# A change to a kernel

A Trainium2 kernel in raw Bass. Each change is traced through the code before it is run; then its result is given, and at the end why.

## The kernel

This version passes the check below. Parts that the changes do not touch are left out, as marked.

~~~python
import numpy as np
T, D = 2048, 512
P = 128
CH = 512
NCH = T // CH
TT = CH // P
KT = D // P
NS = 16
R = 64
F0 = 2048
M0 = F0 // P
HALF = M0 // 2
I1 = 1024
M1 = I1 // P
E, TOPK, CAP, FE = 64, 8, 128, 192
FH = FE // 2
ROW = D + E + 1
# ... lines 18 to 23 stand in the diff
    v = i[:, None] & i[None, :]
    odd = np.zeros((n, n), np.int64)
# ... lines 26 to 28 left out
H4 = hadamard(4).astype(int)
def build(nc, a):
# ... lines 31 to 35 left out
    ds = bass.ds
    top = ExitStack()
    sem = lambda n: top.enter_context(nc.semaphore(n))
    def wait(eng, s, v):
        if not (isinstance(v, int) and v <= 0):
            eng.wait_ge(s, v)
    def sb(ctx, name, shape, dt=fp32):
        return ctx.enter_context(nc.sbuf_tensor(name, shape, dt))
    def chunk(tensor, c):
        return tensor[ds(c * CH, CH), :].rearrange("(t p) d -> p t d", p=P)
    acc = [a["acc0"], a["acc1"]]
    class Norm:
        def __init__(self, n):
            self.bn = sem(n + "_bn")
            self.mv = sem(n + "_mv")
            self.ve = sem(n + "_ve")
            self.rs = sem(n + "_rs")
            self.xn = sem(n + "_xn")
            self.tp = sem(n + "_tp")
            self.xT = sem(n + "_xT")
            self.lo = sem(n + "_lo")
    with top:
        S_const = sem("constants_ready")
# ... lines 59 to 67 left out
        def norm_stats(dve, n, c, src):
# ... lines 69 to 71 left out
            dve.wait_ge(S_const, 1)
# ... lines 73 to 76 left out
        def norm_rstd(pool, n, c):
            pool.wait_ge(S_const, 1)
            pool.wait_ge(n.mv, c + 1)
            nc.gpsimd.tensor_tensor(ve[:, :], mv[:, :, 1], eps[:, :], ALU.add).then_inc(n.ve, 1)
            pool.wait_ge(n.ve, c + 1)
            nc.gpsimd.tensor_tensor(rs[:, :], ve[:, :], neghalf[:, :], ALU.pow).then_inc(n.rs, 1)
        def normalize(n, t, dst, src):
            return nc.vector.tensor_scalar(dst, src[:, t, :], mv[:, t, 0:1], rs[:, t:t + 1],
# ... lines 85 to 92 stand in the diff
            sel = sb(A, "sel", [P, 2 * NS], f32r)
            self32 = sb(A, "self32", [P, 2 * NS])
            vec = sb(A, "vec", [P, 3 * KT + 3 * M0])
            b_dt, dpar, su_ug = vec[:, 0:KT], vec[:, KT:2 * KT], vec[:, 2 * KT:3 * KT]
# ... lines 97 to 100 left out
            cs = sb(A, "cs", [P, M0])
            state = sb(A, "state", [P, KT, NS])
            xin = sb(A, "xin", [P, TT, D])
# ... lines 104 to 107 left out
            dA = [sb(A, f"dA{i}", [P, KT, CH]) for i in range(2)]
            bx = [sb(A, f"bx{i}", [P, KT, CH]) for i in range(2)]
            dtr = xnt[0:R, 0, :]
# ... lines 111 to 127 stand in the diff
            S_sp = sem("sp_sum"); S_dl = sem("delta_ready"); S_u = sem("u_ready"); S_yi = sem("y_init")
            S_bb = sem("b_bcast"); S_cb = sem("c_bcast"); S_dA = sem("dA_ready"); S_bm = sem("bx_made")
# ... lines 130 to 159 stand in the diff
                                     (an[:, :, :], a["A_log"].rearrange("(k p) n -> p k n", p=P)),
                                     (had[:, :, :], a["had"].rearrange("p (s q) -> p s q", s=2)),
# ... lines 162 to 187 stand in the diff
                        pe.wait_ge(n.xn, 4 * c + t + 1)
# ... lines 189 to 212 stand in the diff
                        nc.tensor.matmul(PB[n % 2][:, :], sel[:, n:n + 1].to_broadcast([P, P]), xdr[:, :],
                                         start=True, stop=True).then_inc(S_bb, 1)
# ... lines 215 to 220 stand in the diff
                        for t in range(TT):
                            for k in range(KT):
                                last = nc.tensor.transpose(PF[t][:, k * P:(k + 1) * P], y[:, k, t * P:(t + 1) * P], ident[:, :])
                            last.then_inc(S_yT, 1)
                        for t in range(TT):
                            transposes(n2, c, t, HB[t])
# ... lines 227 to 282 stand in the diff
                    def evac(n, c, t, b, dst):
# ... lines 284 to 306 stand in the diff
                        last.then_inc(S_yi, 1)
                    def decay(c, n):
                        wait(act, S_sc, NS * c + n - 1)
                        for k in range(KT):
                            last = nc.scalar.activation(dA[n % 2][:, k, :], dl[:, k, :], ACT.Exp, scale=an[:, k, n:n + 1])
# ... lines 312 to 355 stand in the diff
                        head(c, f)
                        act.wait_ge(S_dl, c + 1)
# ... lines 358 to 365 stand in the diff
                    def norm(n, c, src):
                        norm_stats(dve, n, c, src)
                        dve.wait_ge(n.rs, c + 1)
                        for t in range(TT):
# ... lines 370 to 401 stand in the diff
                        if n == 0:
                            dve.wait_ge(S_u, c + 1)
                        nc.vector.tensor_tensor(b[:, :, :], u[:, :, :], PB[n % 2][:, :].unsqueeze(1).to_broadcast([P, KT, CH]),
                                                ALU.mult).then_inc(S_bm, 1)
                        dve.wait_ge(S_dA, i + 1)
                        dve.wait_ge(S_bm, i + 1)
                        for k in range(KT):
# ... lines 409 to 415 stand in the diff
                        dve.wait_ge(S_sv, i + 1)
                        nc.vector.tensor_tensor(b[:, :, :], b[:, :, :], PC[n % 2][:, :].unsqueeze(1).to_broadcast([P, KT, CH]),
                                                ALU.mult).then_inc(S_cm, 1)
                    def tail(c):
                        wait(dve, S_x2, 16 * c)
                        for t in range(TT):
                            dve.wait_ge(S_yT, 4 * c + t + 1)
                            nc.vector.tensor_tensor(x1[:, t, :], xin[:, t, :], PF[t][:, :], ALU.add).then_inc(S_x1, 1)
# ... lines 424 to 429 stand in the diff
                            dve.wait_ge(S_th, M0 * c + j + 1)
                            nc.vector.scalar_tensor_tensor(out=th[:, j % 2, :], in0=th[:, j % 2, :], scalar=1.0, in1=g[:, :],
# ... lines 432 to 447 stand in the diff
                    dve.wait_ge(S_w, 16 * 9)
                    dve.wait_ge(S_an, 1)
                    nc.vector.tensor_scalar(an[:, :, :], an[:, :, :], -1.0, None, ALU.mult).then_inc(S_an, 1)
                    nc.vector.tensor_scalar(gsh[:, :], wsg, 0.5 / D ** 0.5, None, ALU.mult).then_inc(S_cs, 1)
                    nc.vector.tensor_tensor(cs[:, :], wsg, wsu, ALU.mult).then_inc(S_cs, 1)
                    dve.wait_ge(S_cs, 2)
                    nc.vector.tensor_tensor(cs[:, :], cs[:, :], su_dp, ALU.mult).then_inc(S_cs, 1)
# ... lines 455 to 473 stand in the diff
                    def add(c, n):
                        i = NS * c + n
                        pool.wait_ge(S_cm, i + 1)
                        wait(pool, S_ya, i)
# ... lines 478 to 511 stand in the diff
            wz = sb(B, "wz", [P, 2, KT, I1], f32r)
            wo = sb(B, "wo", [P, 2, M1, D], f32r)
# ... lines 514 to 516 left out
            before = sb(B, "before", [P, P], bf16)
# ... lines 518 to 525 left out
            xT = sb(B, "xT", [P, 2, KT, CH], f32r)
# ... lines 527 to 538 left out
            S_w = sem("b_weights"); S_big = [sem("b_big0"), sem("b_big1")]; S_sm = sem("b_small")
            S_fm = sem("fold_mm"); S_fh = sem("fold_hi"); S_fl = sem("fold_lo"); S_wh = sem("weight_hi"); S_wl = sem("weight_lo")
            S_xb = sem("xb_in"); S_xr = sem("xr_in"); S_zm = sem("z_mm"); S_xm = sem("xc_mm"); S_tz = sem("z_tanh")
# ... lines 542 to 553 left out
            with nc.Block() as block:
# ... lines 555 to 664 left out
                def _(act):
                    def split_hi(c, t):
                        act.wait_ge(n3.tp, 4 * c + t + 1)
                        nc.scalar.activation(xT[:, 0, :, t * P:(t + 1) * P], BT[t % 2][:, :].rearrange("p (k q) -> p k q", k=KT),
                                             ACT.Copy).then_inc(n3.xT, 1)
# ... lines 670 to 709 left out
                def _(dve):
# ... lines 711 to 718 left out
                    def split_lo(c, t):
                        dve.wait_ge(n3.xT, 4 * c + t + 1)
                        hi = xT[:, 0, :, t * P:(t + 1) * P]
                        nc.vector.tensor_tensor(xT[:, 1, :, t * P:(t + 1) * P], BT[t % 2][:, :].rearrange("p (k q) -> p k q", k=KT),
                                                hi.bitcast(fp32), ALU.subtract).then_inc(n3.lo, 1)
# ... lines 724 to 861 left out
        C = ExitStack()
        with C:
# ... lines 864 to 872 left out
            tok = sb(C, "tok", [P, SLOTS], u32)
# ... lines 874 to 880 left out
            with nc.Block() as block:
# ... lines 882 to 900 left out
                def _(sp):
                    def load(q, i):
                        e = SLOTS * q + i
                        first = isinstance(q, int) and q == 0
# ... lines 905 to 917 left out
                def _(pe):
# ... lines 919 to 941 left out
                    def down(q, i):
# ... lines 943 to 962 left out
                def _(act):
# ... lines 964 to 973 left out
                    def down(q, i):
# ... lines 975 to 990 left out
                def _(dve):
                    def gated(q, i):
# ... lines 993 to 1026 left out
        with Dd:
# ... lines 1028 to 1031 left out
            with nc.Block() as block:
                @block.sync
                def _(sp):
                    for c in range(NCH):
                        sp.dma_start(pa[:, c], chunk(acc[0], c)).then_inc(S_ab[c], 16)
                        sp.dma_start(pb_[:, c], chunk(acc[1], c)).then_inc(S_ab[c], 16)
                    for c in range(NCH):
                        sp.wait_ge(S_s, c + 1)
                        sp.dma_start(chunk(a["out"][0], c), pa[:, c]).then_inc(S_out, 16)
                    sp.wait_ge(S_out, 16 * NCH)
                @block.vector
                def _(dve):
                    for c in range(NCH):
                        dve.wait_ge(S_ab[c], 32)
                        nc.vector.tensor_tensor(pa[:, c], pa[:, c], pb_[:, c], ALU.add).then_inc(S_s, 1)
def arrange(i):
# ... lines 1048 to 1064 left out
    m["ident"] = np.eye(P, dtype=np.float32)
    m["had"] = np.concatenate([h, -h], 1)
# ... lines 1067 to 1072 stand in the diff
    import concourse.bacc as bacc
    from concourse import mybir
    from concourse.bass_utils import run_bass_kernel_spmd
# ... lines 1076 to 1082 stand in the diff
    r = run_bass_kernel_spmd(nc, [{k + "_in": v for k, v in arrays.items()}], core_ids=[0])
    return r.results[0]["out"]
~~~

## The check

Each version is built for the chip and then run in the instruction-level simulator with its race detector on. The run must end, and the outputs must be finite and agree with the reference within bounds. A version can fail by a data race, a semaphore race, a deadlock, NaN or inf, wrong values, a read of memory that it has not written, or a refusal by the build. The simulator fills memory that was never written with NaN and refuses most reads of bytes that still belong to an earlier tile.

## Change 1, to the kernel above

~~~diff
--- before.py
+++ after.py
@@ -18,6 +18,7 @@
 NROWS = T + P
 FAR = 1.0e6
 EPS = 1e-5
+RING = 3
 SLOTS = 4
 def hadamard(n):
     i = np.arange(n)
@@ -85,8 +86,8 @@
                                            ALU.subtract, ALU.mult).then_inc(n.xn, 1)
         A = ExitStack()
         with A:
-            wug = sb(A, "wug", [P, KT, 2 * F0])
-            wdn = sb(A, "wdn", [P, M0, D])
+            wug = sb(A, "wug", [P, KT, 2 * F0], f32r)
+            ring = sb(A, "ring", [P, RING, 2 * D], f32r)
             had = sb(A, "had", [P, 2, P])
             wxp = sb(A, "wxp", [P, KT, P])
             wdt = sb(A, "wdt", [R, D])
@@ -111,17 +112,26 @@
             xdr = sb(A, "xdr", [P, CH], f32r)
             x1 = sb(A, "x1", [P, TT, D])
             wsdp = x1[:, TT - 1, :]
-            xn2T = sb(A, "xn2T", [P, KT, CH])
-            act8 = sb(A, "act8", [P, HALF, CH])
             th = sb(A, "th", [P, 2, CH])
-            raw = [act8[:, 4 * i:4 * i + 4, :] for i in range(2)]
+            with ExitStack() as prep_only:
+                raw_u = sb(prep_only, "raw_u", [P, 2, 4, 512])
+                raw_d = sb(prep_only, "raw_d", [P, 2, M0 * P])
+                staged = sb(prep_only, "staged", [P, 8, 512], f32r)
+            raw = [raw_u[:, i, :, :] for i in range(2)]
+            rawd, sums = raw_d[:, 0, :], raw_d[:, 1, :]
+            stage_u = [staged[:, i, :] for i in range(4)]
+            stage_d = [[staged[:, 4 + 2 * i + part, :] for part in range(2)] for i in range(2)]
+            xn2T = sb(A, "xn2T", [P, 2, KT, CH], f32r)
+            act8 = sb(A, "act8", [P, 2, HALF, CH], f32r)
             PB, PC, PF = bank[0:2], bank[2:4], bank[4:8]
             HB = [bank[0], bank[1], bank[2], bank[3]]
             n1, n2 = Norm("n1"), Norm("n2")
             S_x = sem("x_in"); S_w = sem("weights_in")
-            S_raw = [sem("raw_in0"), sem("raw_in1")]
-            S_wsc = sem("raw_scaled"); S_pmm = sem("prep_mm"); S_pev = sem("prep_ev")
-            S_bf = sem("butterfly"); S_bc = sem("butterfly_copied"); S_sel = sem("selectors")
+            S_raw = [sem("raw_in0"), sem("raw_in1")]; S_rawd = sem("raw_down_in")
+            S_wsc = sem("raw_scaled"); S_pmm = sem("prep_mm"); S_ph = sem("prep_hi"); S_pl = sem("prep_lo")
+            S_bf = sem("butterfly"); S_sel = sem("selectors")
+            S_su = [sem(f"up_stored{i}") for i in range(4)]; S_sd = [sem(f"down_stored{i}") for i in range(2)]
+            S_ring = [sem(f"ring_in{i}") for i in range(RING)]; S_dk = sem("down_block_used")
             S_an = sem("decay_rates"); S_cs = sem("scales_ready"); S_st0 = sem("state_zeroed")
             S_xd = sem("xdbl_mm"); S_hi = sem("xdbl_hi"); S_h2 = sem("xdbl_split"); S_dt = sem("dt_mm")
             S_abs = sem("sp_abs"); S_exp = sem("sp_exp"); S_ln = sem("sp_ln"); S_rel = sem("sp_relu")
@@ -130,30 +140,68 @@
             S_sc = sem("scanned"); S_sv = sem("state_saved"); S_cm = sem("h_weighted"); S_ya = sem("y_added")
             S_yT = sem("y_transposed"); S_x1 = sem("x1_made")
             S_g = sem("gate_mm"); S_up = sem("up_mm"); S_th = sem("tanh_done"); S_hg = sem("half_gated")
-            S_gt = sem("gated"); S_dm = sem("down_mm"); S_de = sem("down_added"); S_x2 = sem("x2_stored")
-            S_fill = sem("slots_filled"); S_z = sem("fill_tile")
-            fill = th[:, :, :].rearrange("p a b -> p (a b)")[:, 0:ROW]
-            ffn_steps = [("up", j) for j in range(HALF)] + [("down", 0)] + \
-                        [("up", j) for j in range(HALF, M0)] + [("down", 1)]
-            ffn_slots = [[s] for s in ffn_steps[:4]] + [[s] for s in ffn_steps[4:]] + [[], []]
-            GROUPS = 12
+            S_gt = sem("gated"); S_ah = sem("gated_hi"); S_al = sem("gated_lo")
+            S_dm = sem("down_mm"); S_de = sem("down_added"); S_x2 = sem("x2_stored")
+            S_fill = sem("slots_filled")
+            ups = lambda h: [[("up", HALF * h + j)] for j in range(HALF)]
+            downs = lambda h: [[("down", 4 * h + q), ("down", 4 * h + q + 1)] for q in (0, 2)]
+            ffn_slots = ups(0) + downs(0) + ups(1) + downs(1)
+            NSLOT = len(ffn_slots)
+            serves = [("up", j) for j in range(HALF)] + [("down", k) for k in range(HALF)] + \
+                     [("up", j) for j in range(HALF, M0)] + [("down", k) for k in range(HALF, M0)]
+            LOADS = len(serves)
+            per_chunk = [len(range(r, LOADS, RING)) for r in range(RING)]
+            load_of = {w: s for s, w in enumerate(serves)}
+            def ring_ready(pe, c, what):
+                s = load_of[what]
+                r = s % RING
+                pe.wait_ge(S_ring[r], 16 * (per_chunk[r] * c + s // RING + 1))
+                return ring[:, r, :]
+            kinds = ["u", "u", "d"] * 4
+            number_of = [kinds[:i].count(kinds[i]) for i in range(len(kinds))]
+            prep_slots = {2: 0} | {4 + n: n + 1 for n in range(len(kinds) - 1)}
             with nc.Block() as block:
                 @block.sync
                 def _(sp):
-                    def load_x(c):
-                        wait(sp, S_x1, 4 * c)
-                        sp.dma_start(xin[:, :, :], chunk(a["x"][0], c)).then_inc(S_x, 16)
-                    def raw_group(g):
-                        if g >= 2:
-                            sp.wait_ge(S_pmm, 4 * (g - 1))
-                        if g < 4:
-                            src = a["wdT"].rearrange("(m p) h -> p m h", p=P)[:, 4 * g:4 * g + 4, :]
+                    def load_raw(kind, g):
+                        if kind == "d":
+                            src = a["wdT"].rearrange("(m p) h -> p m h", p=P)[:, :, P * g:P * g + P]
+                            sp.dma_start(rawd.rearrange("p (m h) -> p m h", m=M0), src).then_inc(S_rawd, 16)
                         else:
-                            w = a["wgT"] if g < 8 else a["wuT"]
-                            b = g % 4
-                            src = w.rearrange("(k p) i -> p k i", p=P)[:, :, 512 * b:512 * b + 512]
-                        sp.dma_start(raw[g % 2], src).then_inc(S_raw[g % 2], 16)
-                    load_x(0)
+                            src = a["wgT" if g < 4 else "wuT"].rearrange("(k p) i -> p k i", p=P)[:, :, 512 * (g % 4):512 * (g % 4) + 512]
+                            sp.dma_start(raw[g % 2], src).then_inc(S_raw[g % 2], 16)
+                    def store_prep(i):
+                        g = number_of[i]
+                        for m in range(4):
+                            sp.wait_ge(S_pl, 4 * i + m + 1)
+                            if kinds[i] == "u":
+                                b = g % 4
+                                dst = a["w_up"].rearrange("(b j) p k w c -> b w k p j c", b=4)[b, g // 4, m]
+                                sp.dma_start(dst, stage_u[m].rearrange("p (j c) -> p j c", j=4).bitcast(fp32)).then_inc(S_su[m], 16)
+                            else:
+                                for part in range(2):
+                                    dst = a["w_down"].rearrange("(x m) p s (g c) -> m s g p x c", x=4, g=4)[m, part, g]
+                                    sp.dma_start(dst, stage_d[m % 2][part].rearrange("p (x c) -> p x c", x=4).bitcast(fp32)).then_inc(S_sd[m % 2], 16)
+                    def fill_slots(e, n):
+                        sp.dma_start(a["slots"][ds(e * P, n * P), :].rearrange("(e p) c -> p e c", p=P),
+                                     a["empty"].unsqueeze(1).to_broadcast([P, n, ROW])).then_inc(S_fill, 16)
+                    def zero_rows(c):
+                        sp.dma_start(chunk(acc[1], c), a["empty"][:, 0:D].unsqueeze(1).to_broadcast([P, TT, D])).then_inc(S_fill, 16)
+                    def load_ring(c, s, first=False):
+                        r = s % RING
+                        if not first:
+                            kind, j = serves[s - RING if s >= RING else max(range(r, LOADS, RING))]
+                            b = c if s >= RING else c - 1
+                            if kind == "up":
+                                sp.wait_ge(S_up, M0 * b + j + 1)
+                            elif j % HALF == HALF - 1:
+                                sp.wait_ge(S_dm, 8 * b + 4 * (j // HALF) + 4)
+                            else:
+                                sp.wait_ge(S_dk, 2 * (HALF - 1) * b + (HALF - 1) * (j // HALF) + j % HALF + 1)
+                        kind, j = serves[s]
+                        src = a["w_up"][j].rearrange("p k w c -> p (k w c)") if kind == "up" else a["w_down"][j].rearrange("p s h -> p (s h)")
+                        sp.dma_start(ring[:, r, :].bitcast(fp32), src).then_inc(S_ring[r], 16)
+                    sp.dma_start(xin[:, :, :], chunk(a["x"][0], 0)).then_inc(S_x, 16)
                     for dst, src in ((ident[:, :], a["ident"]), (wxp[:, :, 0:96], a["wxpT"].rearrange("(k p) e -> p k e", p=P)),
                                      (wxp[:, :, 96:P], a["wxpT"][:, 64:96].rearrange("(k p) e -> p k e", p=P)),
                                      (wdt[:, :], a["wdtT"]), (vec[:, :], a["vec"]),
@@ -162,26 +210,47 @@
                                      (self32[:, :], a["sel"]),
                                      (wsdp, a["ws_dp"].unsqueeze(0).to_broadcast([P, D]))):
                         sp.dma_start(dst, src).then_inc(S_w, 16)
-                    for g in range(GROUPS):
-                        raw_group(g)
-                    sp.wait_ge(S_z, 2)
-                    sp.dma_start(a["slots"].rearrange("(e p) c -> p e c", p=P),
-                                 fill.unsqueeze(1).to_broadcast([P, E, ROW])).then_inc(S_fill, 16)
+                    load_raw("u", 0); load_raw("d", 0); load_raw("u", 1)
                     for v in acc:
-                        sp.dma_start(v[T:NROWS, :], fill[:, 0:D]).then_inc(S_fill, 16)
-                    sp.dma_start(acc[1][0:T, :].rearrange("(t p) d -> p t d", p=P),
-                                 fill[:, 0:D].unsqueeze(1).to_broadcast([P, NCH * TT, D])).then_inc(S_fill, 16)
-                    load_x(1)
-                    with sp.Fori(1, NCH - 1) as c:
+                        sp.dma_start(v[T:NROWS, :], a["empty"][:, 0:D]).then_inc(S_fill, 16)
+                    for i, kind in enumerate(kinds):
+                        store_prep(i)
+                        g = number_of[i] + (2 if kind == "u" else 1)
+                        if g < kinds.count(kind):
+                            sp.wait_ge(S_pmm, 4 * i + 4)
+                            load_raw(kind, g)
+                    for s in S_su:
+                        sp.wait_ge(s, 16 * 8)
+                    for s in S_sd:
+                        sp.wait_ge(s, 16 * 16)
+                    for s in range(RING):
+                        load_ring(0, s, first=True)
+                    fill_slots(0, E // 4)
+                    zero_rows(0)
+                    sp.wait_ge(S_x1, 4)
+                    sp.dma_start(xin[:, :, :], chunk(a["x"][0], 1)).then_inc(S_x, 16)
+                    def iteration(c, following):
+                        for s in range(RING, LOADS):
+                            load_ring(c - 1, s)
+                            if s in (4, 7, 18, 21):
+                                fill_slots(c * (E // 4) + 4 * (4, 7, 18, 21).index(s), 4)
+                        zero_rows(c)
                         sp.wait_ge(S_de, 8 * c)
                         sp.dma_start(chunk(a["x2"], c - 1), x1[:, :, :]).then_inc(S_x2, 16)
-                        sp.wait_ge(S_x1, 4 * c + 4)
-                        sp.dma_start(xin[:, :, :], chunk(a["x"][0], c + 1)).then_inc(S_x, 16)
-                    for c in (NCH - 2, NCH - 1):
-                        sp.wait_ge(S_de, 8 * (c + 1))
-                        sp.dma_start(chunk(a["x2"], c), x1[:, :, :]).then_inc(S_x2, 16)
+                        for s in range(RING):
+                            load_ring(c, s)
+                        if following:
+                            sp.wait_ge(S_x1, 4 * c + 4)
+                            sp.dma_start(xin[:, :, :], chunk(a["x"][0], c + 1)).then_inc(S_x, 16)
+                    with sp.Fori(1, NCH - 1) as c:
+                        iteration(c, True)
+                    iteration(NCH - 1, False)
+                    for s in range(RING, LOADS):
+                        load_ring(NCH - 1, s)
+                    sp.wait_ge(S_de, 8 * NCH)
+                    sp.dma_start(chunk(a["x2"], NCH - 1), x1[:, :, :]).then_inc(S_x2, 16)
                     sp.wait_ge(S_x2, 16 * NCH)
-                    sp.wait_ge(S_fill, 64)
+                    sp.wait_ge(S_fill, 16 * (2 + 1 + 4 * (NCH - 1) + NCH))
                 @block.tensor
                 def _(pe):
                     def transposes(n, c, t, b):
@@ -189,24 +258,24 @@
                         for k in range(KT):
                             last = nc.tensor.transpose(b[:, k * P:(k + 1) * P], xnt[:, t % 2, k * P:(k + 1) * P], ident[:, :])
                         last.then_inc(n.tp, 1)
-                    def head(c, ffn):
+                    def head(c, side):
                         wait(pe, S_bm, NS * c)
                         wait(pe, S_cm, NS * c)
-                        wait(pe, n2.xT, 4 * c)
+                        wait(pe, n2.lo, 4 * c)
                         for t in range(TT):
                             transposes(n1, c, t, HB[t])
-                        ffn(0)
+                        side(0)
                         pe.wait_ge(n1.xT, 4 * c + 4)
                         for k in range(KT):
                             last = nc.tensor.matmul(HB[0][:, :], wxp[:, k, :], y[:, k, :], start=(k == 0), stop=(k == KT - 1))
                         last.then_inc(S_xd, 1)
-                        ffn(1)
+                        side(1)
                         pe.wait_ge(S_h2, c + 1)
                         for k in range(KT):
                             nc.tensor.matmul(HB[(k + 1) % 4][:, :], wdt[:, k * P:(k + 1) * P], dtr,
                                              start=True, stop=True).then_inc(S_dt, 1)
-                        ffn(2)
-                        ffn(3)
+                        side(2)
+                        side(3)
                         pe.wait_ge(S_rel, 4 * c + 4)
                     def bcast(c, n):
                         wait(pe, S_bm, NS * c + n - 1 if n >= 2 else 0)
@@ -215,6 +284,12 @@
                         wait(pe, S_cm, NS * c + n - 1 if n >= 2 else 0)
                         nc.tensor.matmul(PC[n % 2][:, :], sel[:, NS + n:NS + n + 1].to_broadcast([P, P]), xdr[:, :],
                                          start=True, stop=True).then_inc(S_cb, 1)
+                    def states(c, side):
+                        bcast(c, 0)
+                        for n in range(NS):
+                            if n + 1 < NS:
+                                bcast(c, n + 1)
+                            side(4 + n)
                     def tail(c):
                         wait(pe, S_de, 8 * c)
                         pe.wait_ge(S_ya, NS * (c + 1))
@@ -227,56 +302,67 @@
                     def ffn_step(c, kind, j):
                         if kind == "up":
                             if j == 0:
-                                pe.wait_ge(n2.xT, 4 * c + 4)
+                                pe.wait_ge(n2.lo, 4 * c + 4)
                             if j == HALF:
                                 pe.wait_ge(S_de, 8 * c + 4)
                             if j % HALF >= 2:
                                 pe.wait_ge(S_gt, M0 * c + j - 1)
+                            lo = ring_ready(pe, c, (kind, j)).rearrange("p (k w q) -> p k w q", k=KT, w=2)
                             for which, s in ((0, S_g), (1, S_up)):
                                 b = PF[2 * (j % 2) + which]
+                                w0 = which * F0 + j * P
                                 for k in range(KT):
-                                    w0 = which * F0 + j * P
-                                    last = nc.tensor.matmul(b[:, :], wug[:, k, w0:w0 + P], xn2T[:, k, :],
-                                                            start=(k == 0), stop=(k == KT - 1))
+                                    nc.tensor.matmul(b[:, :], wug[:, k, w0:w0 + P], xn2T[:, 0, k, :], start=(k == 0), stop=False)
+                                    nc.tensor.matmul(b[:, :], wug[:, k, w0:w0 + P], xn2T[:, 1, k, :], start=False, stop=False)
+                                    last = nc.tensor.matmul(b[:, :], lo[:, k, which, :], xn2T[:, 0, k, :], start=False, stop=(k == KT - 1))
                                 last.then_inc(s, 1)
                         else:
-                            pe.wait_ge(S_gt, M0 * c + HALF * (j + 1))
-                            for t in range(TT):
-                                for k in range(HALF):
-                                    last = nc.tensor.matmul(PF[t][:, :], act8[:, k, t * P:(t + 1) * P], wdn[:, HALF * j + k, :],
-                                                            start=(k == 0), stop=(k == HALF - 1))
-                                last.then_inc(S_dm, 1)
+                            half, k0 = j // 4, 2 * (j % 4)
+                            if k0 == 0:
+                                pe.wait_ge(S_gt, M0 * c + HALF * (half + 1))
+                            pe.wait_ge(S_al, M0 * c + HALF * half + k0 + 2)
+                            for k in (k0, k0 + 1):
+                                w = ring_ready(pe, c, ("down", HALF * half + k)).rearrange("p (s h) -> p s h", s=2)
+                                for t in range(TT):
+                                    tok = slice(t * P, (t + 1) * P)
+                                    nc.tensor.matmul(PF[t][:, :], act8[:, 0, k, tok], w[:, 0, :], start=(k == 0), stop=False)
+                                    nc.tensor.matmul(PF[t][:, :], act8[:, 0, k, tok], w[:, 1, :], start=False, stop=False)
+                                    last = nc.tensor.matmul(PF[t][:, :], act8[:, 1, k, tok], w[:, 0, :], start=False, stop=(k == HALF - 1))
+                                    if k == HALF - 1:
+                                        last.then_inc(S_dm, 1)
+                                if k < HALF - 1:
+                                    last.then_inc(S_dk, 1)
                     def ffn(c):
                         return lambda slot: [ffn_step(c, *s) for s in ffn_slots[slot]]
-                    def prep(g):
-                        pe.wait_ge(S_raw[g % 2], 16 * (g // 2 + 1))
-                        if g < 4:
-                            pe.wait_ge(S_wsc, g + 1)
+                    def prep(slot):
+                        if slot not in prep_slots:
+                            return
+                        i = prep_slots[slot]
+                        g = number_of[i]
+                        if kinds[i] == "u":
+                            pe.wait_ge(S_raw[g % 2], 16 * (g // 2 + 1))
+                        else:
+                            pe.wait_ge(S_bf, 4 * g + 4)
                         for m in range(4):
-                            wait(pe, S_pev, 4 * (g - 1) + m + 1 if g else 0)
+                            wait(pe, S_pl, 4 * (i - 1) + m + 1 if i else 0)
                             for k in range(4):
-                                last = nc.tensor.matmul(PF[m][:, :], had[:, 0 if H4[m][k] > 0 else 1, :], raw[g % 2][:, k, :],
+                                x = raw[g % 2][:, k, :] if kinds[i] == "u" else \
+                                    rawd.rearrange("p (x m h) -> p x m h", x=4, m=4)[:, :, k, :]
+                                last = nc.tensor.matmul(PF[m][:, :], had[:, 0 if H4[m][k] > 0 else 1, :], x,
                                                         start=(k == 0), stop=(k == 3))
                             last.then_inc(S_pmm, 1)
                     pe.wait_ge(S_w, 16 * 9)
                     pe.wait_ge(S_sel, 1)
-                    head(0, lambda slot: None)
-                    for n in range(NS):
-                        bcast(0, n)
-                        if n < GROUPS:
-                            prep(n)
-                    pe.wait_ge(S_pev, 4 * GROUPS)
-                    pe.wait_ge(S_bf, 8)
-                    pe.wait_ge(S_bc, 4)
+                    head(0, prep)
+                    states(0, prep)
+                    pe.wait_ge(S_pl, 4 * len(kinds))
                     tail(0)
                     with pe.Fori(1, NCH) as c:
                         f = ffn(c - 1)
                         head(c, f)
-                        for n in range(NS):
-                            bcast(c, n)
-                            f(4 + n)
+                        states(c, f)
                         tail(c)
-                    for slot in range(len(ffn_slots)):
+                    for slot in range(NSLOT):
                         ffn(NCH - 1)(slot)
                 @block.scalar
                 def _(act):
@@ -284,23 +370,23 @@
                         act.wait_ge(n.tp, 4 * c + t + 1)
                         nc.scalar.activation(dst[:, :, t * P:(t + 1) * P], b[:, :].rearrange("p (k q) -> p k q", k=KT),
                                              ACT.Copy).then_inc(n.xT, 1)
-                    def head(c, ffn):
+                    def head(c, side):
                         for t in range(TT):
                             evac(n1, c, t, HB[t], y)
-                        ffn(0)
+                        side(0)
                         act.wait_ge(S_xd, c + 1)
                         nc.scalar.activation(dtr, HB[0][0:R, :], ACT.Copy)
                         nc.scalar.activation(xdr[:, :], HB[0][:, :], ACT.Copy).then_inc(S_hi, 1)
-                        ffn(1)
+                        side(1)
                         for k in range(KT):
                             act.wait_ge(S_dt, 4 * c + k + 1)
                             nc.scalar.activation(dl[:, k, :], HB[(k + 1) % 4][:, :], ACT.Abs, bias=b_dt[:, k:k + 1]).then_inc(S_abs, 1)
                         act.wait_ge(S_abs, 4 * c + 4)
                         nc.scalar.activation(dl[:, :, :], dl[:, :, :], ACT.Exp, scale=-1.0).then_inc(S_exp, 1)
-                        ffn(2)
+                        side(2)
                         act.wait_ge(S_exp, c + 1)
                         nc.scalar.activation(u[:, :, :], dl[:, :, :], ACT.Ln, bias=1.0).then_inc(S_ln, 1)
-                        ffn(3)
+                        side(3)
                         act.wait_ge(S_u, c + 1)
                         for k in range(KT):
                             last = nc.scalar.activation(y[:, k, :], y[:, k, :], ACT.Copy, scale=dpar[:, k:k + 1])
@@ -312,44 +398,46 @@
                         last.then_inc(S_dA, 1)
                     def tail(c):
                         for t in range(TT):
-                            evac(n2, c, t, HB[t], xn2T)
+                            evac(n2, c, t, HB[t], xn2T[:, 0, :, :])
                     def ffn_step(c, kind, j):
                         if kind == "up":
                             act.wait_ge(S_g, M0 * c + j + 1)
                             if j >= 2:
-                                act.wait_ge(S_gt, M0 * c + j - 1)
+                                act.wait_ge(S_al, M0 * c + j - 1)
                             nc.scalar.activation(th[:, j % 2, :], PF[2 * (j % 2)][:, :], ACT.Tanh, scale=gsh[:, j:j + 1]).then_inc(S_th, 1)
+                    def split_hi(c, kind, j):
+                        if kind == "up":
+                            act.wait_ge(S_gt, M0 * c + j + 1)
+                            nc.scalar.activation(act8[:, 0, j % HALF, :], th[:, j % 2, :], ACT.Copy).then_inc(S_ah, 1)
                     def ffn(c):
-                        return lambda slot: [ffn_step(c, *s) for s in ffn_slots[slot]]
-                    def prep(g):
+                        def f(slot):
+                            for s in ffn_slots[slot - 1] if slot >= 1 else ():
+                                ffn_step(c, *s)
+                                split_hi(c, *s)
+                        return f
+                    def prep(slot):
+                        if slot - 1 not in prep_slots:
+                            return
+                        i = prep_slots[slot - 1]
+                        g = number_of[i]
                         for m in range(4):
-                            act.wait_ge(S_pmm, 4 * g + m + 1)
-                            if g < 4:
-                                nc.scalar.activation(wdn[:, 4 * g + m, :], PF[m][:, :], ACT.Copy).then_inc(S_pev, 1)
+                            act.wait_ge(S_pmm, 4 * i + m + 1)
+                            if kinds[i] == "u":
+                                nc.scalar.activation(wug[:, m, 512 * g:512 * g + 512], PF[m][:, :], ACT.Copy,
+                                                     scale=su_ug[:, m:m + 1]).then_inc(S_ph, 1)
                             else:
-                                b = g - 4
-                                nc.scalar.activation(wug[:, m, 512 * b:512 * b + 512], PF[m][:, :], ACT.Copy,
-                                                     scale=su_ug[:, m:m + 1]).then_inc(S_pev, 1)
-                    def butterfly_copy(i):
-                        lo = (0, 2, 0, 1)[i]
-                        act.wait_ge(S_bf, 2 * i + 2)
-                        nc.scalar.activation(wdn[:, 4 * lo:4 * lo + 4, :], (x1, xn2T)[i % 2][:, :, :], ACT.Copy).then_inc(S_bc, 1)
+                                wait(act, S_sd[m % 2], 32 * (2 * g + m // 2))
+                                nc.scalar.activation(stage_d[m % 2][0], PF[m][:, :], ACT.Copy).then_inc(S_ph, 1)
                     act.wait_ge(S_w, 16 * 9)
                     nc.scalar.activation(an[:, :, :], an[:, :, :], ACT.Exp).then_inc(S_an, 1)
                     nc.scalar.activation(sel[:, :], self32[:, :], ACT.Copy).then_inc(S_sel, 1)
-                    head(0, lambda slot: None)
+                    head(0, prep)
                     act.wait_ge(S_an, 2)
+                    act.wait_ge(S_dl, 1)
                     for n in range(NS):
-                        if n == 0:
-                            act.wait_ge(S_dl, 1)
                         decay(0, n)
-                        if n < GROUPS:
-                            prep(n)
-                        if n >= 10 and n % 2 == 0:
-                            butterfly_copy((n - 10) // 2)
-                    butterfly_copy(3)
+                        prep(4 + n)
                     act.wait_ge(S_cs, 4)
-                    act.wait_ge(S_fill, 64)
                     tail(0)
                     with act.Fori(1, NCH) as c:
                         f = ffn(c - 1)
@@ -358,8 +446,9 @@
                         for n in range(NS):
                             decay(c, n)
                             f(4 + n)
+                        f(NSLOT)
                         tail(c)
-                    for slot in range(len(ffn_slots)):
+                    for slot in range(NSLOT + 1):
                         ffn(NCH - 1)(slot)
                 @block.vector
                 def _(dve):
@@ -370,32 +459,32 @@
                             if t >= 2:
                                 dve.wait_ge(n.tp, 4 * c + t - 1)
                             normalize(n, t, xnt[:, t % 2, :], src)
-                    def head(c, ffn):
+                    def head(c, side):
                         dve.wait_ge(S_x, 16 * (c + 1))
                         wait(dve, n2.tp, 4 * c)
                         norm(n1, c, xin)
-                        ffn(0)
+                        side(0)
                         dve.wait_ge(S_hi, c + 1)
                         nc.vector.tensor_tensor(xdr[96:P, :], HB[0][96:P, :], xdr[96:P, :].bitcast(fp32), ALU.subtract).then_inc(S_h2, 1)
-                        ffn(1)
+                        side(1)
                         wait(dve, S_ya, NS * c)
                         for k in range(KT):
                             dve.wait_ge(S_abs, 4 * c + k + 1)
                             nc.vector.tensor_scalar(bx[0][:, k, :], HB[(k + 1) % 4][:, :], b_dt[:, k:k + 1], 0.0, ALU.add, ALU.max).then_inc(S_rel, 1)
-                        ffn(2)
+                        side(2)
                         dve.wait_ge(S_exp, c + 1)
                         nc.vector.tensor_scalar(bx[1][:, :, :], dl[:, :, :], 1.0, 1.0, ALU.add, ALU.subtract).then_inc(S_sp, 1)
                         dve.wait_ge(S_sp, 3 * c + 1)
                         nc.vector.tensor_tensor(bx[1][:, :, :], dl[:, :, :], bx[1][:, :, :], ALU.subtract).then_inc(S_sp, 1)
                         dve.wait_ge(S_sp, 3 * c + 2)
                         nc.vector.tensor_tensor(bx[1][:, :, :], bx[1][:, :, :], bx[0][:, :, :], ALU.add).then_inc(S_sp, 1)
-                        ffn(3)
+                        side(3)
                         dve.wait_ge(S_ln, c + 1)
                         dve.wait_ge(S_sp, 3 * c + 3)
                         nc.vector.tensor_tensor(dl[:, :, :], u[:, :, :], bx[1][:, :, :], ALU.add).then_inc(S_dl, 1)
                         dve.wait_ge(S_dl, c + 1)
                         nc.vector.tensor_tensor(u[:, :, :], dl[:, :, :], y[:, :, :], ALU.mult).then_inc(S_u, 1)
-                    def scan(c, n, ffn):
+                    def scan(c, n, side):
                         b, i = bx[n % 2], NS * c + n
                         dve.wait_ge(S_bb, i + 1)
                         wait(dve, S_ya, i - 1)
@@ -409,7 +498,7 @@
                             last = nc.vector.tensor_tensor_scan(b[:, k, :], dA[n % 2][:, k, :], b[:, k, :], state[:, k, n:n + 1],
                                                                 ALU.mult, ALU.add)
                         last.then_inc(S_sc, 1)
-                        ffn(4 + n)
+                        side(4 + n)
                         dve.wait_ge(S_sc, i + 1)
                         nc.vector.tensor_copy(state[:, :, n:n + 1], b[:, :, CH - 1:CH]).then_inc(S_sv, 1)
                         dve.wait_ge(S_cb, i + 1)
@@ -424,6 +513,11 @@
                         dve.wait_ge(S_x1, 4 * c + 4)
                         dve.wait_ge(n1.tp, 4 * c + 4)
                         norm(n2, c, x1)
+                        for t in range(TT):
+                            dve.wait_ge(n2.xT, 4 * c + t + 1)
+                            tok = slice(t * P, (t + 1) * P)
+                            nc.vector.tensor_tensor(xn2T[:, 1, :, tok], HB[t][:, :].rearrange("p (k q) -> p k q", k=KT),
+                                                    xn2T[:, 0, :, tok].bitcast(fp32), ALU.subtract).then_inc(n2.lo, 1)
                     def ffn_step(c, kind, j):
                         if kind == "up":
                             g, up = PF[2 * (j % 2)], PF[2 * (j % 2) + 1]
@@ -432,16 +526,33 @@
                                                            op0=ALU.add, op1=ALU.mult).then_inc(S_hg, 1)
                             dve.wait_ge(S_up, M0 * c + j + 1)
                             dve.wait_ge(S_hg, M0 * c + j + 1)
-                            nc.vector.scalar_tensor_tensor(out=act8[:, j % HALF, :], in0=up[:, :], scalar=cs[:, j:j + 1],
+                            nc.vector.scalar_tensor_tensor(out=th[:, j % 2, :], in0=up[:, :], scalar=cs[:, j:j + 1],
                                                            in1=th[:, j % 2, :], op0=ALU.mult, op1=ALU.mult).then_inc(S_gt, 1)
-                        else:
+                        elif j % 4 == 3:
+                            half = j // 4
                             for t in range(TT):
-                                dve.wait_ge(S_dm, 8 * c + 4 * j + t + 1)
-                                if j == 1:
+                                dve.wait_ge(S_dm, 8 * c + 4 * half + t + 1)
+                                if half == 1:
                                     dve.wait_ge(S_de, 8 * c + t + 1)
                                 nc.vector.tensor_tensor(x1[:, t, :], x1[:, t, :], PF[t][:, :], ALU.add).then_inc(S_de, 1)
                     def ffn(c):
-                        return lambda slot: [ffn_step(c, *s) for s in ffn_slots[slot]]
+                        return lambda slot: [ffn_step(c, *s) for s in (ffn_slots[slot - 1] if slot >= 1 else ())]
+                    def prep(slot):
+                        if slot - 1 not in prep_slots:
+                            return
+                        i = prep_slots[slot - 1]
+                        g = number_of[i]
+                        for m in range(4):
+                            dve.wait_ge(S_ph, 4 * i + m + 1)
+                            if kinds[i] == "u":
+                                wait(dve, S_su[m], 16 * g)
+                                nc.vector.scalar_tensor_tensor(out=stage_u[m], in0=PF[m][:, :], scalar=su_ug[:, m:m + 1],
+                                                               in1=wug[:, m, 512 * g:512 * g + 512].bitcast(fp32),
+                                                               op0=ALU.mult, op1=ALU.subtract).then_inc(S_pl, 1)
+                            else:
+                                wait(dve, S_sd[m % 2], 32 * (2 * g + m // 2))
+                                nc.vector.tensor_tensor(stage_d[m % 2][1], PF[m][:, :], stage_d[m % 2][0].bitcast(fp32),
+                                                        ALU.subtract).then_inc(S_pl, 1)
                     nc.vector.memset(state[:, :, :], 0.0).then_inc(S_st0, 1)
                     nc.vector.memset(eps[:, :], EPS)
                     nc.vector.memset(neghalf[:, :], -0.5).then_inc(S_const, 1)
@@ -455,19 +566,18 @@
                     dve.wait_ge(S_cs, 3)
                     nc.vector.tensor_scalar(cs[:, :], cs[:, :], 0.5 / (D * F0 ** 0.5), None, ALU.mult).then_inc(S_cs, 1)
                     dve.wait_ge(S_st0, 1)
-                    nc.vector.memset(fill[:, 0:ROW - 1], 0.0).then_inc(S_z, 1)
-                    head(0, lambda slot: None)
+                    head(0, prep)
                     for n in range(NS):
-                        scan(0, n, lambda slot: None)
-                    dve.wait_ge(S_bc, 4)
+                        scan(0, n, prep)
                     tail(0)
                     with dve.Fori(1, NCH) as c:
                         f = ffn(c - 1)
                         head(c, f)
                         for n in range(NS):
                             scan(c, n, f)
+                        f(NSLOT)
                         tail(c)
-                    for slot in range(len(ffn_slots)):
+                    for slot in range(NSLOT + 1):
                         ffn(NCH - 1)(slot)
                 @block.gpsimd
                 def _(pool):
@@ -478,34 +588,49 @@
                         if n == 0:
                             pool.wait_ge(S_yi, c + 1)
                         nc.gpsimd.tensor_tensor(y[:, :, :], y[:, :, :], bx[n % 2][:, :, :], ALU.add).then_inc(S_ya, 1)
-                    def butterfly(i, second):
-                        lo, hi = ((0, 1), (2, 3), (0, 2), (1, 3))[i]
-                        p, q = wdn[:, 4 * lo:4 * lo + 4, :], wdn[:, 4 * hi:4 * hi + 4, :]
-                        if not second:
-                            pool.wait_ge(S_pev, 16)
-                            wait(pool, S_bc, i)
-                            wait(pool, S_bf, 2 * i)
-                            nc.gpsimd.tensor_tensor((x1, xn2T)[i % 2][:, :, :], p, q, ALU.add).then_inc(S_bf, 1)
+                    def split_lo(c, slot):
+                        for kind, j in ffn_slots[slot - 1] if slot >= 1 else ():
+                            if kind == "up":
+                                pool.wait_ge(S_const, 1)
+                                pool.wait_ge(S_ah, M0 * c + j + 1)
+                                nc.gpsimd.tensor_tensor(act8[:, 1, j % HALF, :], th[:, j % 2, :], act8[:, 0, j % HALF, :].bitcast(fp32),
+                                                        ALU.subtract).then_inc(S_al, 1)
+                    def butterfly(g, part):
+                        p, q = (rawd, sums) if part == 1 else (sums, rawd)
+                        if part == 0:
+                            pool.wait_ge(S_rawd, 16 * (g + 1))
+                            v = rawd.rearrange("p (m h) -> p m h", m=M0)
+                            nc.gpsimd.tensor_tensor(v, v, wsdp[:, g * P:(g + 1) * P].unsqueeze(1).to_broadcast([P, M0, P]), ALU.mult).then_inc(S_wsc, 1)
+                            return
+                        if part == 1:
+                            pool.wait_ge(S_wsc, g + 1)
+                            pool.wait_ge(S_bf, 4 * g) if g else None
                         else:
-                            pool.wait_ge(S_bf, 2 * i + 1)
-                            nc.gpsimd.tensor_tensor(q, p, q, ALU.subtract).then_inc(S_bf, 1)
+                            pool.wait_ge(S_bf, 4 * g + 2)
+                        shape = "p (a b c) -> p a b c" if part == 1 else "p (b a c) -> p a b c"
+                        pv, qv = (v.rearrange(shape, a=2, b=2) for v in (p, q))
+                        for i, op in enumerate((ALU.add, ALU.subtract)):
+                            nc.gpsimd.tensor_tensor(qv[:, :, i, :], pv[:, :, 0, :], pv[:, :, 1, :], op).then_inc(S_bf, 1)
                     pool.wait_ge(S_w, 16 * 9)
-                    nc.gpsimd.iota(fill[:, ROW - 1:ROW], [[0, 1]], base=T, channel_multiplier=1,
-                                   allow_small_or_imprecise_dtypes=True).then_inc(S_z, 1)
                     norm_rstd(pool, n1, 0)
-                    for g in range(4):
-                        pool.wait_ge(S_raw[g % 2], 16 * (g // 2 + 1))
-                        nc.gpsimd.tensor_tensor(raw[g % 2], raw[g % 2], wsdp.unsqueeze(1).to_broadcast([P, 4, D]), ALU.mult).then_inc(S_wsc, 1)
+                    for part in range(3):
+                        butterfly(0, part)
                     for n in range(NS):
                         add(0, n)
-                        if n >= 8:
-                            butterfly((n - 8) // 2, n % 2 == 1)
+                        if 2 <= n < 11:
+                            butterfly((n + 1) // 3, (n + 1) % 3)
                     norm_rstd(pool, n2, 0)
                     with pool.Fori(1, NCH) as c:
                         norm_rstd(pool, n1, c)
+                        for slot in range(4):
+                            split_lo(c - 1, slot)
                         for n in range(NS):
+                            split_lo(c - 1, 4 + n)
                             add(c, n)
+                        split_lo(c - 1, NSLOT)
                         norm_rstd(pool, n2, c)
+                    for slot in range(NSLOT + 1):
+                        split_lo(NCH - 1, slot)
         B = ExitStack()
         with B:
             wx = sb(B, "wx", [P, 2, KT, I1], f32r)
@@ -1067,6 +1192,7 @@
     m["sel"] = sel
     m["before"] = np.triu(np.ones((P, P), np.float32), 1)
     m["first_slot"] = np.broadcast_to((np.arange(E) * P + 1).astype(np.float32), (P, E))
+    m["empty"] = np.concatenate([np.zeros((P, D + E), np.float32), (T + np.arange(P, dtype=np.float32)).reshape(P, 1)], 1)
     m["number"] = np.arange(P, dtype=np.float32).reshape(P, 1)
     return {k: np.ascontiguousarray(v) for k, v in m.items()}
 def kernel(**inputs):
@@ -1076,7 +1202,8 @@
     nc = bacc.Bacc("TRN2", target_bir_lowering=False, num_devices=1, dynamic_dma_scratch_size=8192)
     arrays = arrange(inputs)
     a = {k: nc.dram_tensor(k + "_in", v.shape, mybir.dt.from_np(v.dtype), kind="ExternalInput").ap() for k, v in arrays.items()}
-    for name, shape in (("x2", (T, D)), ("acc0", (NROWS, D)), ("acc1", (NROWS, D)), ("slots", (E * P, ROW))):
+    for name, shape in (("x2", (T, D)), ("acc0", (NROWS, D)), ("acc1", (NROWS, D)), ("slots", (E * P, ROW)),
+                        ("w_up", (M0, P, KT, 2, P)), ("w_down", (M0, P, 2, D))):
         a[name] = nc.dram_tensor(name, shape, mybir.dt.float32, kind="Internal").ap()
     a["out"] = nc.dram_tensor("out", (1, T, D), mybir.dt.float32, kind="ExternalOutput").ap()
     build(nc, a)
~~~

### Trace

1. The diff, hunk by hunk.
- `RING = 3`.
- `wug` becomes f32r; `wdn` goes; `ring` is `[P, 3, 1024]` f32r.
- `xn2T` and `act8` become hi/lo f32r pairs laid over `raw_u`, `raw_d`, `staged`.
- Semaphores: new `S_rawd`, `S_ph`, `S_pl`, `S_su`, `S_sd`, `S_ring`, `S_dk`, `S_ah`, `S_al`; removed `S_pev`, `S_bc`, `S_z`.
- `ffn_slots` has 20 slots; tables `serves`, `prep_slots`.
- SP: preparation stores, ring loads, fills from `a["empty"]`.
- PE: `states` with an early broadcast, three matmuls per product, streamed down weights.
- ACT, DVE, Pool: work one slot later, hi/lo splits, new butterfly.
- New DRAM `w_up`, `w_down`, input `empty`.

2. Space, in bytes per partition. `wug` 65536, `ring` 12288, `had`+`wxp`+`wdt` 5120, `sel`+`self32`+`vec`+`state` 752, `xin` 8192, `y`+`dl`+`u` 24576 (declarations left out, sizes from use), `xnt` 4096, `dA`+`bx` 32768, `xdr` 2048, `x1` 8192, `th` 4096, overlay 49152. Sum 216816, plus about 1 KiB for `ident`, `an`, `gsh`, `cs` and statistics: about 217800. The change adds -32768+12288+8192+16384 = 4096, so the passing code stood near 213700, already over 208 KiB (212992). `dynamic_dma_scratch_size=8192` in place of the 16 KiB that the Trainium skill's SBUF page subtracts gives 221184. It fits by about 3 KiB.

3. Overlay. `xn2T` (16384) covers `raw_u` (16384); `act8[:,0]` covers `raw_d`, and `act8[:,1]` covers `staged`. Can `tail(0)` write `xn2T` while PE reads `raw_u`? ACT waits on `n2.tp`, raised by PE after `pe.wait_ge(S_pl, 4 * len(kinds))`, 48; every preparation matmul is done. Can `act8[:,1]` be written under a store? SP waits `S_su` 128 and `S_sd` 256 before its first ring load, PE's up 0 waits on that load, and Pool's write follows through `S_g`, `S_gt`, `S_ah`. Closed. `wsdp` in `x1` is last read before `S_bf` reaches 16, which precedes PE's last preparation and so DVE's `x1` write.

4. Preparation on SP. `kinds` holds 8 u and 4 d. Up stage m is stored once per g: 8*16 = 128. Down slot m%2 gets 2 m times 2 parts per g: 4*4*16 = 256. ACT and DVE wait `32 * (2 * g + m // 2)`: for g=1, m=2 it is 96, after g0m0, g0m2 and g1m0. All earlier stores on the semaphore are counted, with no later one in flight. Raw u g+2 is loaded after `S_pmm` 4i+4, when buffer g%2 is free.

5. Can preparation lock up? PE takes i=5 (d, g=1) in slot 8, n=4, and wants `S_bf` 8. Pool makes that after `add(0,4)`, which needs DVE scan 4. Scan 4 needs broadcast 4, already sent, and side(8), which is i=4, sent by PE in slot 7. No cycle. Rawd g=1 is loaded after store i=2; DVE does i=2 in scan 2, before the add 2 that precedes `butterfly(1,0)`. g=2 pairs with scan 5 and g=3 with scan 8 likewise. The last, i=11 in slot 14, n=10, needs `butterfly(3,2)` after add 10, and scan 10 needs only i=10.

6. Is the transform right? PE combines inner block index m of `(x m h)`. Pool part 1 combines the low bit of x and part 2, through `(b a c)`, the high bit. Part 1 reads `rawd` and writes `sums`; part 2 goes back after `S_bf` 4g+2. Four increments per g match PE's 4g+4. The store view `(x m)` puts block 4x+m in place. For up, block 4b+j, index w=g//4 and k=m match PE's `lo[:, k, which, :]`.

7. Ring. `LOADS`=32, `per_chunk`=[11,11,10]. Load 0 of chunk 1 reuses slot 0 after serve 30 (down 14): `S_dk` 14*0+7+6+1=14, the last of the chunk's 14 increments. Slot 1 follows serve 31 (down 15): `S_dm` 8. Slot 2 follows 29 (down 13): `S_dk` 13. A middle load, s=10, follows serve 7 (up 7): `S_up` 8. PE waits for chunk 1 serve 0: 16*(11+1)=192, twelve loads. Only one load per slot is outstanding, so the wait cannot be met by a different DMA. The final reads are by the last of the `t` matmuls, and the TensorE page says matmuls complete in program order.

8. Chunk pipeline. Slot 8 on PE wants `S_gt` 8, made in DVE side(8), scan 4; broadcast 5 went out earlier and needs only scan 3's `S_cm`. Slot 9 wants `S_al` 8, made by Pool's `split_lo(8)` before add 4. Up 8 in slot 10 waits `S_de` 4, made in DVE side(10), scan 6, whose broadcast 6 came before slot 9. The last slot 19 is added by `f(NSLOT)` before DVE `tail`, and PE's tail waits `S_de` 8c. SP stores x2 after that and loads the next xin only after `S_x1`; DVE tail wants `S_x2` 16c, supplied before SP waits. No cycle.

9. Reuse of `th`. Tanh j waits `S_al` for j-2, which implies Pool's read, and ACT's own read came earlier through `S_ah`. For j=0 of the next chunk, PE has already waited for all 16 `S_al` before its `S_g`. `act8` for j=8 is written after `S_g`, raised after the down matmuls of half 0. Closed.

10. PSUM. DVE's lo read of `HB[t]` waits `n2.xT`, ACT then being on another bank; PE's next head waits `n2.lo`. In preparation, ACT reads `PF[m]`, DVE after `S_ph`, PE overwrites after `S_pl`. No same-bank pair of engines is left unordered. Each DVE split takes one PSUM tensor; Pool takes none.

11. Early broadcast: n+1 waits `S_bm` and `S_cm` for n-1, the last use of that bank. It starts after `S_rel`, so the `HB` banks are free.

12. Fills. Increments: 2+1+12+4 = 19, equal to the final wait. Slots cover 0..15, then 16 per iteration for c=1..3: 64. `empty` carries T+p in its last column, as the iota did.

13. Legality. Stores and ring loads use `.bitcast(fp32)`, so no cast on an HWDGE queue, as the DMA page requires. The bytes were written rounded as f32r by ACT and DVE. Whether the build accepts an f32r matmul operand whose writer is an fp32 DMA, and the moving view `[P,4,P]` against a 512-wide output, the Trainium skill does not say. The element counts agree at 512.

14. Forecast: no ordering, count or space fault was found. The riskiest access is `ring`: its overwrite is closed by the `S_up`/`S_dk`/`S_dm` waits in `load_ring`, and its first read by `ring_ready`, with DRAM ready through the `S_su` and `S_sd` waits. The remaining doubt is a build rule on f32r operands. A pass is expected.

Verdict before the run: it passes the check (chance of passing: 80 in 100).

### Result

The version passed the check.

## Why change 1 passed

A near version deadlocked:

~~~text
DeadlockException: Deadlock detected!
simulate(): machine quiescent with 42 timeline(s) still parked — deadlock:
  core 0 I-2581: parked on SemWait { wait: SyncWait { sync_type: semaphore, id: 132, ant_name: Some("down_stored0"), wait_mode: sem_ge_imm, wait_value: Some(32), wait_reg: None }, receive_overhead_ns: 8 }
  core 0 I-3222: parked on SemWait { wait: SyncWait { sync_type: semaphore, id: 155, ant_name: Some("dA_ready"), wait_mode: sem_ge_imm, wait_value: Some(4), wait_reg: None }, receive_overhead_ns: 11 }
[cut]
~~~

From that version to this one:

~~~diff
--- before.py
+++ after.py
@@ -539,7 +539,7 @@
                         return lambda slot: [ffn_step(c, *s) for s in (ffn_slots[slot - 1] if slot >= 1 else ())]
                     def prep(slot):
-                        if slot - 2 not in prep_slots:
+                        if slot - 1 not in prep_slots:
                             return
-                        i = prep_slots[slot - 2]
+                        i = prep_slots[slot - 1]
                         g = number_of[i]
                         for m in range(4):
@@ -567,5 +567,5 @@
                     nc.vector.tensor_scalar(cs[:, :], cs[:, :], 0.5 / (D * F0 ** 0.5), None, ALU.mult).then_inc(S_cs, 1)
                     dve.wait_ge(S_st0, 1)
-                    head(0, lambda slot: None)
+                    head(0, prep)
                     for n in range(NS):
                         scan(0, n, prep)
~~~

The easiest place to break was the down-weight staging. ACT evacuates four blocks m through two buffers, `stage_d[m % 2]`. At m=2 it executes `wait(act, S_sd[m % 2], 32 * (2 * g + m // 2))`. For g=0 that is 32, both parts of m=0 stored, and SP stores them only after DVE's `S_pl`. DVE must therefore work through the first blocks of the item before ACT can issue its next decay. The passing line is DVE's `if slot - 1 not in prep_slots:`, the same offset as ACT's. Item 2 falls in slot 6 on both engines: ACT after `decay(0, 2)`, DVE in scan 2, which needs only `S_dA` 3.

The near version used `slot - 2`, so DVE reached item 2 in slot 7, inside scan 3. Scan 3 first waits for `S_dA` 4, the printed `dA_ready` wait of I-3222. `decay(0, 3)` would raise it, but ACT is held in item 2, likely I-2581, on `down_stored0` at 32. SP in turn needs `S_pl` 9, which DVE makes only after that wait. The cycle follows from the code, and the message shows both waits. The later butterfly of each down group also holds its place: item 5 is done by DVE in scan 5, after adds 2 to 4.

On a chip. No chip run of this version is shown, and a pass in the simulator leaves that open.

The trace in hindsight. The forecast was right. Steps 4 and 5 came closest to the deciding point. Step 4 recounted the `S_sd` thresholds correctly, and step 5 placed item 2 in scan 2, but its search for a cycle covered PE, Pool, DVE and SP's load of `rawd`, and left ACT out. It never asked whether ACT, held at m=2 on a store, could still feed the scan in which DVE makes that store possible. Step 2 took some sizes from use, since declarations are left out; the result settles that the allocation fits. It also settles, for this build, the step 13 doubts about DMA-loaded f32r operands and the `[P,4,P]` moving view.

To carry over. When a preparation step is spread over engines by slot number and stages more blocks than it has buffers, check that the consumer that frees a buffer runs in a slot reachable without the blocked producer's next slot.
